# A change to a kernel

A Trainium2 kernel in raw Bass for eight cores. Each change is traced through the code before it is run; then its result is given, and at the end why.

## The inputs

The reference program's inputs, by name, type and shape, before any split over the cores:

~~~text
x: float32 [1, 96, 512, 512]
L0_conv_qkv_w: float32 [288, 96]
L0_conv_qkv_b: float32 [288]
L0_conv_dw_w: float32 [288, 1, 3, 3]
L0_conv_dw_b: float32 [288]
L0_conv_proj_w: float32 [96, 96]
L0_conv_proj_b: float32 [96]
L0_conv_temperature: float32 [6, 1, 1]
L0_conv_rel_bias_table: float32 [225, 6]
L0_ffn_W1: float32 [384, 96]
L0_ffn_b1: float32 [384]
L0_ffn_W2: float32 [96, 384]
L0_ffn_b2: float32 [96]
~~~

## The kernel

This version passes the check below. Parts that the changes do not touch are left out, as marked.

~~~python
import concourse.bass as bass
from concourse import mybir
from contextlib import ExitStack
FP32, FP16, FP8 = mybir.dt.float32, mybir.dt.float16, mybir.dt.float8e5
ALU, ACT, AX = mybir.AluOpType, mybir.ActivationFunctionType, mybir.AxisListType
CORES = 8
WS = 8
NP = WS * WS
NW = 8
PX = NW * NP
NQ = PX // 128
STEPS = (0, -1, 1)
XB = 4
CB = 2
OB = 2
def qkv_row_order(C, PC):
    rows = [range(0, C), range(2 * C, 2 * C + PC), range(C, 2 * C), range(2 * C + PC, 2 * C + 2 * PC),
            range(2 * C + 2 * PC, 3 * C)]
    return [i for r in rows for i in r]
def metaformer_block_kernel(nc, x_chan, x_pix, conv_rows, dw_taps, matrices, rel_table, out):
    N, C = x_chan.shape[0], x_chan.shape[1]
    HEADS = rel_table.shape[0]
    HD = C // HEADS
    PAIRS = HEADS // 2
    PC = 2 * HD
    KA = C + 1
    CONV = 3 * C
    WIDE = 2 * 128
    DY = 3 * CONV
    E = 128 - C
    KR = 3 * E + 6
    MT = (matrices.shape[1] - 128 - NW // 2 * PC - 7 - NP - C) // (1 + 128 + C)
    HID = MT * 128
    SIDE = 2 * WS - 1
    REL_RUN = (WS - 1) * SIDE + WS
    TILE_M = [C + PC, C + PC, PC]
    ctx = ExitStack()
    with ctx:
        ctx.enter_context(nc.allow_non_contiguous_dma(reason="small weights and the bias table"))
        def sb(name, shape, dt=FP32):
            return ctx.enter_context(nc.sbuf_tensor(name, shape, dt))
        def sem(name):
            return ctx.enter_context(nc.semaphore(name))
        mats = sb("mats", [128, matrices.shape[1]])
        at = 0
        def part(rows, cols):
            nonlocal at
            at += cols
            return mats[0:rows, at - cols:at]
        ident = part(128, 128)
        head_mask = part(C, NW // 2 * PC)
        row_parity, col_parity = part(C, 2), part(128, 2)
        edge_rows = part(128, NP)[3 * E:KR, :]
        proj_bias, temp_col, b2_col, b1_col = part(C, 1), part(C, 1), part(C, 1), part(128, MT)
        projT, w1_f = part(C, C), part(C, HID)
        w2_f = part(128, MT * C)
        eps = sb("eps", [128, 2, NQ])
        rows = sb("rows", [128, 3, C + 11])
        dw_all = sb("dw_all", [KA, 3, DY])
        row_max = sb("row_max", [128, 3, 3])
        row_scale = sb("row_scale", [128, 3])
        row_inv = sb("row_inv", [128, 3])
        unscale = sb("unscale", [128, 3])
        w_scaled = sb("w_scaled", [128, 3, KA])
        b_scaled = sb("b_scaled", [128, 3, KA])
        wT = sb("wT", [KA, CONV])
        folded = sb("folded", [KA, 3, DY])
        fold_hi = sb("fold_hi", [KA, 3, DY], FP16)
        fold_lo = sb("fold_lo", [KA, 3, DY], FP16)
        conv_a = sb("conv_a", [128, 3, DY], FP16)
        conv_b = sb("conv_b", [128, 3, DY], FP16)
        conv_r = sb("conv_r", [KR, DY], FP16)
        w1T = sb("w1T", [C, HID], FP8)
        w2T = sb("w2T", [128, MT * C], FP8)
        b1_q, b2_q = sb("b1_q", [128, MT], FP8), sb("b2_q", [C, 1], FP8)
        b1_f, b2_f = sb("b1_f", [128, MT]), sb("b2_f", [C, 1])
        rel_rows = sb("rel_rows", [128, HEADS, WS * SIDE])
        rel_max = sb("rel_max", [128, HEADS])
        rel_shift = sb("rel_shift", [128, HEADS, NP])
        rel_exp = sb("rel_exp", [128, HEADS, NP])
        rel_bias = rel_rows[:, :, :].rearrange("p r (a b) -> p r a b", b=SIDE)[:, :, ::-1, WS - 1::-1]
        xc = sb("xc", [C, CB, PX])
        xp = sb("xp", [128, XB, NQ, C])
        ln_st, ln_mv = sb("ln_st", [128, 2, NQ, 6]), sb("ln_mv", [128, 2, NQ, 2])
        ln_var, ln_log, ln_y, ln_ta, ln_tb, ln_r, ln_nb = (
            sb(f"ln_{n}", [128, 2, NQ]) for n in ("var", "log", "y", "ta", "tb", "r", "nb"))
        xn = [sb("xn1", [128, NQ, C]), sb("xn2", [128, NQ, C], FP8)]
        ident_q = sb("ident_q", [128, 128], FP8)
        x1_pix = sb("x1_pix", [128, NQ, C])
        xa = sb("xa", [128, 2, PX], FP16)
        xb = sb("xb", [128, 2, PX], FP16)
        xr = sb("xr", [KR, 2, PX], FP16)
        qv_sb = sb("qv_sb", [C + PC, 2, PX])
        kv_sb = sb("kv_sb", [C + PC, 2, PX])
        v2_sb = sb("v2_sb", [NW // 2 * PC, 2, 2 * NP])
        v_sb = sb("v_sb", [C, 2, PX])
        qk_sq = sb("qk_sq", [C, 2, PX])
        qk_ss = sb("qk_ss", [C, 2, NW])
        qk_cl = sb("qk_cl", [C, 2, NW])
        qk_ln = sb("qk_ln", [C, 2, NW])
        qk_y = sb("qk_y", [C, 2, NW])
        qk_ta = sb("qk_ta", [C, 2, NW])
        qk_tb = sb("qk_tb", [C, 2, NW])
        qk_r = sb("qk_r", [C, 2, NW])
        qn = sb("qn", [C, 2, PX])
        kn = sb("kn", [C, PX])
        kx = sb("kx", [C, 2, NW, 2, NP])
        qT = sb("qT", [128, NW // 2, C])
        kT = sb("kT", [128, NW // 2, C])
        p_sp = sb("p_sp", [128, 2, PAIRS, NW // 2, 2, NP])
        z_sp = sb("z_sp", [128, PAIRS, NW // 2, 2])
        rz_sp = sb("rz_sp", [128, NW // 2, PAIRS, 2])
        vn = sb("vn", [128, NW // 2, C])
        g_ch = sb("g_ch", [C, NW, PC])
        gm_ch = sb("gm_ch", [C, NW])
        gs_ch = sb("gs_ch", [C, NW, PC])
        e_ch = sb("e_ch", [C, NW, PC])
        z_ch = sb("z_ch", [C, NW])
        rz_ch = sb("rz_ch", [C, NW])
        a_ch = sb("a_ch", [C, NW, PC])
        aT_ch = sb("aT_ch", [C, 2, NW, PC])
        u_sb = sb("u_sb", [C, PX])
        att_sb = sb("att_sb", [C, PX])
        x1 = sb("x1", [C, 2, PX])
        x2q = sb("x2q", [C, PX], FP8)
        h16 = sb("h16", [128, MT, PX], FP16)
        hb16 = sb("hb16", [128, MT, PX], FP16)
        hq = sb("hq", [128, MT, PX], FP8)
        f16 = sb("f16", [C, PX], FP16)
        fb16 = sb("fb16", [C, PX], FP16)
        o_sb = sb("o_sb", [C, OB, PX])
        conv_ps = [ctx.enter_context(nc.psum_tensor(f"conv_ps{j}", [128, PX], FP32)) for j in range(3)]
        turn_ps = ctx.enter_context(nc.psum_tensor("turn_ps", [128, 2, 512], FP32))
        wide_ps = ctx.enter_context(nc.psum_tensor("wide_ps", [128, 3, 512], FP32))
# ... lines 135 to 146 left out
        names = ("cva cvb cvc qv kv v2 qsq ksq qss kss qkcl qkln qky qkta qktb qkr qn kn "
                 "tq tk qT kT sp p_sp z_sp rz_sp gps g_ch gm_ch gs_ch "
                 "pb e_ch z_ch rz_ch a_ch aT_ch vps vn ups u0 u1 attps att_sb yps x1 x2ps x2q hps h16 hb16 hq fps f16 "
                 "fb16 out xps1 xh_hi xh_lo xT2 xs2").split()
        names += "st1 st2 mv1 mv2 lnvar lnlog lny lnta lntb lnr lnnb xn1 xn2".split()
        done = {n: sem("s_" + n) for n in names}
        def after(eng, name, unit, per=1):
            if 0 <= unit < N:
                eng.wait_ge(done[name], (unit + 1) * per)
        def after_latest(eng, *steps):
            for step in steps:
                if 0 <= step[1] < N:
                    return after(eng, *step)
        def live(unit):
            return 0 <= unit < N
        LAG = 5
        def after_set(eng, name, u):
            eng.wait_ge(done[name], u + 1)
        def sides(u):
            return slice(0 if live(u) else 1, 2 if live(u - LAG) else 1)
        PARTS = [STEPS[i] + 1 for i in range(3)]
        UPPER_MOVES = 2
        MOVES = 8
        BIAS_MOVES = 3
        THIRDS = 5
        PARTED = HEADS
        def parted(eng, unit):
            if 0 <= unit < N:
                eng.wait_ge(s_kx[unit % 2], 16 * PARTED * (unit // 2 + 1))
        V_PARTS = 2 + NW // 2
        def gathered(eng, unit):
            if 0 <= unit < N:
                eng.wait_ge(s_v[unit % 2], 16 * V_PARTS * (unit // 2 + 1))
        ROW = WS * 2
        def by_pair(ap):
            return ap.rearrange("p (i r m) -> p i r m", r=WS, m=ROW)
        def unpaired(ap):
            return ap.rearrange("p (i n h) -> p i h n", n=NP, h=2)
        def both_heads():
            return wide_ps[0:C, 0:2, :].rearrange("p h (i a n) -> p (h i) a n", a=2, n=NP)
        def by_half(ap):
            return ap.rearrange("p (i h n) -> p i h n", n=NP, h=2)
        def per_window(ap):
            return ap.rearrange("p (w n) -> p w n", n=NP)
        SLOTS = range(-5, N - 3)
        LAST_SLOTS = range(N - 3, N + 2)
        def units(t):
            return t + 5, t + 4, t + 3, t + 2, t + 1, t, t - 1, t - 2
        def last_units(t):
            return units(t)[3:]
        FILLS = 5
        PREPS = 6
        TURNS = 6
        block = ctx.enter_context(nc.Block())
        @block.sync
        def _(sp):
            def load_pix(u):
                if live(u):
                    after(sp, "xn1", u - XB, NQ)
                    sp.dma_start(xp[:, u % XB, :, :], x_pix[u]).then_inc(s_xp[u % XB], 16)
            def load_chan(u):
                if live(u):
                    after(sp, "x1", u - CB)
                    sp.dma_start(xc[:, u % CB, :], x_chan[u]).then_inc(s_xc[u % CB], 16)
            def part_heads(n):
                after(sp, "kn", n)
                after(sp, "sp", n - 2, PAIRS)
                for h in range(HEADS):
                    rows_h = slice(h * HD, (h + 1) * HD)
                    sp.dma_start(kx[rows_h, n % 2, :, h % 2, :], per_window(kn[rows_h, :])).then_inc(s_kx[n % 2], 16)
            def gather_v(n):
                after(sp, "qv", n)
                after(sp, "v2", n)
                after(sp, "kv", n)
                after(sp, "vps", n - 2)
                side = n % 2
                sp.dma_start(v_sb[0:PC, side, :], qv_sb[C:C + PC, side, :]).then_inc(s_v[side], 16)
                for i in range(NW // 2):
                    sp.dma_start(v_sb[2 * PC:C, side, i * 2 * NP:(i + 1) * 2 * NP],
                                 v2_sb[i * PC:(i + 1) * PC, side, :]).then_inc(s_v[side], 16)
                sp.dma_start(v_sb[PC:2 * PC, side, :], kv_sb[C:C + PC, side, :]).then_inc(s_v[side], 16)
            def move_thirds(a):
                after(sp, "xh_hi", a)
                side = a % 2
                sp.dma_start(xa[C:128, side, :], xa[E:2 * E, side, :]).then_inc(s_thirds[side], 16)
                sp.dma_start(xb[C:128, side, :], xa[0:E, side, :]).then_inc(s_thirds[side], 16)
                for dy in STEPS:
                    r0, r1 = max(0, -dy), WS - max(0, dy)
                    sp.dma_start(by_pair(xr[(dy + 1) * E:(dy + 2) * E, side, :])[:, :, r0:r1, :],
                                 by_pair(xa[2 * E:C, side, :])[:, :, r0 + dy:r1 + dy, :]).then_inc(s_thirds[side], 16)
# ... lines 237 to 280 left out
        def _(act):
            act.dma_start(mats[:, :], matrices).then_inc(s_mats, 16)
            nc.scalar.preload_act_table_set("natural_log_exp_and_others")
            for half in range(2):
                for rn in range(WS):
                    p0 = half * NP + rn * WS
                    act.dma_start(
                        rel_rows[p0:p0 + WS, :, 0:REL_RUN],
                        bass.AP(rel_table.tensor, rn * SIDE,
                                [[1, WS], [SIDE * SIDE, HEADS], [1, REL_RUN]])).then_inc(s_rel, 16)
            def normalise(g):
                after_set(act, "lnnb", g + LAG)
                after(act, "x2ps", g - 1)
                for j in range(NQ):
                    nc.scalar.activation(xn[1][:, j, :], x1_pix[:, j, :], ACT.Identity, bias=ln_nb[:, 1, j:j + 1],
                                         scale=ln_r[:, 1, j:j + 1], saturate=False).then_inc(done["xn2"], 1)
            def guess(u):
                i = sides(u)
                after_set(act, "lnvar", u)
                nc.scalar.activation(ln_log[:, i, :], ln_var[:, i, :], ACT.Ln).then_inc(done["lnlog"], 1)
                after_set(act, "lnlog", u)
                nc.scalar.activation(ln_y[:, i, :], ln_log[:, i, :], ACT.Exp, scale=-0.5).then_inc(done["lny"], 1)
            act.wait_ge(s_turned, TURNS)
            nc.scalar.activation(wT[:, :], turn_ps[0:KA, 0, 0:CONV], ACT.Copy).then_inc(s_wT, 1)
            act.wait_ge(s_fill, FILLS)
            guess(0)
            for i, dy in enumerate(PARTS):
                act.wait_ge(s_fold, i + 1)
                nc.scalar.activation(fold_hi[:, dy, :], folded[:, dy, :], ACT.Copy).then_inc(s_hi, 1)
            def evacuate(u, j, dst, name):
                gathered(act, u - 2)
                nc.scalar.activation(by_half(dst[:, u % 2, :]), unpaired(conv_ps[j][:, :]), ACT.Copy,
                                     scale=unscale[:, j:j + 1]).then_inc(done[name], 1)
            def square(u, j, sq_name, sum_name):
                after(act, sum_name, u - 1)
                nc.scalar.activation(qk_sq[:, j, :], conv_ps[j][0:C, :], ACT.Square,
                                     scale=unscale[0:C, j:j + 1]).then_inc(done[sq_name], 1)
            def evacuate_v2(c):
                after(act, "cvc", c)
                gathered(act, c - 2)
                nc.scalar.activation(v2_sb[:, c % 2, :].rearrange("p (h n) -> p h n", h=2),
                                     conv_ps[2][:, 0:2 * NP].rearrange("p (n h) -> p h n", h=2), ACT.Copy,
                                     scale=unscale[:, 2:3]).then_inc(done["v2"], 1)
            def spatial_exp(s, r):
                act.wait_ge(done["sp"], s * PAIRS + r + 1)
                nc.scalar.activation(p_sp[:, s % 2, r, :, :, :].rearrange("p w a n -> p (w a n)"), wide_ps[:, r, :],
                                     ACT.Exp).then_inc(done["p_sp"], 1)
            def weighted_v(m):
                after(act, "ups", m)
                nc.scalar.activation(per_window(u_sb), both_heads()[:, :, 0, :], ACT.Copy, scale=row_parity[:, 0:1])\
                   .then_inc(done["u0"], 1)
            def guess_norms(n):
                after(act, "qkcl", n)
                nc.scalar.activation(qk_ln[:, :, :], qk_cl[:, :, :], ACT.Ln).then_inc(done["qkln"], 1)
                after(act, "qkln", n)
                nc.scalar.activation(qk_y[:, :, :], qk_ln[:, :, :], ACT.Exp, scale=-0.5)\
                  .then_inc(done["qky"], 1)
            def spatial_exps(s):
                after(act, "ups", s - 2)
                after(act, "z_sp", s - 2)
                for r in range(PAIRS):
                    spatial_exp(s, r)
            def channel_exp(s):
                after(act, "gs_ch", s)
                nc.scalar.activation(e_ch[:, :, :], gs_ch[:, :, :], ACT.Exp).then_inc(done["e_ch"], 1)
            def attended(m):
                after(act, "attps", m)
                nc.scalar.activation(att_sb[:, :], conv_ps[2][0:C, :], ACT.Copy).then_inc(done["att_sb"], 1)
            def eight_bits(g, bank):
                after(act, "x2ps", g)
                nc.scalar.activation(x2q[:, :], conv_ps[bank][0:C, :], ACT.Copy, saturate=False)\
                  .then_inc(done["x2q"], 1)
            def hidden_sums(g):
                after(act, "hps", g)
                nc.scalar.activation(h16[:, :, :], wide_ps[:, :, :], ACT.Copy).then_inc(done["h16"], 1)
            def turned_qk(n):
                after(act, "tq", n)
                nc.scalar.activation(qT[:, :, :].rearrange("p a c -> p (a c)"), turn_ps[:, 0, 0:NQ * C],
                                     ACT.Copy).then_inc(done["qT"], 1)
                after(act, "tk", n)
                nc.scalar.activation(kT[:, :, :].rearrange("p a c -> p (a c)"), turn_ps[:, 1, 0:NQ * C],
                                     ACT.Copy).then_inc(done["kT"], 1)
            def hidden_bits(g):
                after(act, "hb16", g, MT)
                nc.scalar.activation(hq[:, :, :], hb16[:, :, :], ACT.Copy, saturate=False)\
                  .then_inc(done["hq"], 1)
            def attended_pixels(m):
                after(act, "xT2", m)
                nc.scalar.activation(x1_pix[:, :, :].rearrange("p j c -> p (j c)"), conv_ps[2][:, 0:NQ * C],
                                     ACT.Copy).then_inc(done["xs2"], 1)
            def network_sums(g, bank):
                after(act, "fps", g)
                after(act, "fb16", g - 1)
                nc.scalar.activation(f16[:, :], bank[0:C, :], ACT.Copy).then_inc(done["f16"], 1)
            for t in SLOTS:
                b, a, c, n, s, m, g, f = units(t)
                if live(n):
                    after(act, "cvb", n)
                    evacuate(n, 1, kv_sb, "kv")
                    square(n, 1, "ksq", "kss")
                if live(c):
                    evacuate_v2(c)
                if live(g):
                    normalise(g)
                if live(n):
                    guess_norms(n)
                if live(f):
                    network_sums(f, wide_ps[:, 2, :])
                if live(m):
                    weighted_v(m)
                if live(g):
                    eight_bits(g, 2)
                if live(a):
                    after(act, "xps1", a)
                    nc.scalar.activation(xa[0:C, a % 2, :], conv_ps[1][0:C, :], ACT.Copy)\
                      .then_inc(done["xh_hi"], 1)
                if a == 0:
                    act.wait_ge(s_lo, 3)
                    for dy in range(3):
                        act.dma_start(conv_r[3 * E + 3 + dy:3 * E + 4 + dy, :], fold_lo[C:KA, dy, :])\
                           .then_inc(s_bias, 16)
                if live(c):
                    after(act, "cva", c)
                    evacuate(c, 0, qv_sb, "qv")
                    square(c, 0, "qsq", "qss")
                if live(m):
                    attended(m)
                if live(s):
                    spatial_exps(s)
                    channel_exp(s)
# ... lines 411 to 423 left out
            for t in LAST_SLOTS:
# ... lines 425 to 432 left out
                if live(f):
                    network_sums(f, conv_ps[0])
                if live(n):
                    guess_norms(n)
# ... lines 437 to 457 left out
        def _(dve):
            dve.wait_ge(s_rows, 16)
            for i, cols in enumerate((slice(0, KA), slice(C + 2, C + 11), slice(C + 1, C + 2))):
                last = nc.vector.tensor_reduce(row_max[:, :, i], rows[:, :, cols], AX.X, ALU.max,
                                               apply_absolute_value=True)
            last.then_inc(s_prep, 1)
            dve.wait_ge(s_prep, 1)
# ... lines 465 to 484 left out
            def statistics(i, u, src):
                for j in range(NQ):
                    nc.vector.bn_stats(ln_st[:, i - 1, j, :], src(j)).then_inc(done[f"st{i}"], 1)
                after(dve, f"st{i}", u, NQ)
                for j in range(NQ):
                    nc.vector.bn_aggr(ln_mv[:, i - 1, j, :], ln_st[:, i - 1, j, :]).then_inc(done[f"mv{i}"], 1)
            def variances(u):
                i = sides(u)
                after(dve, "mv1", u, NQ)
                after(dve, "mv2", u - LAG, NQ)
                nc.vector.tensor_tensor(ln_var[:, i, :], ln_mv[:, i, :, 1], eps[:, i, :], ALU.add)\
                  .then_inc(done["lnvar"], 1)
# ... lines 497 to 516 left out
            def lower_input(a):
                after(dve, "xh_hi", a)
                nc.vector.tensor_tensor(xb[0:C, a % 2, :], conv_ps[1][0:C, :], xa[0:C, a % 2, :],
                                        ALU.subtract).then_inc(done["xh_lo"], 1)
            def sum_squares(n, half, sq_name, name):
                after(dve, sq_name, n)
                nc.vector.tensor_reduce(qk_ss[:, half, :].rearrange("p (i h) -> p i h", h=2),
                                        unpaired(qk_sq[:, half, :]), AX.X, ALU.add).then_inc(done[name], 1)
            def refine_all(u):
                for step in range(4):
                    refine(u + LAG, step)
# ... lines 528 to 540 left out
            def unit_norm(n, j, dst, src, name):
                nc.vector.tensor_tensor(per_window(dst), per_window(src[0:C, n % 2, :]),
                                        qk_r[:, j, :].unsqueeze(2).to_broadcast([C, NW, NP]),
                                        ALU.mult).then_inc(done[name], 1)
            def fold(i, dy):
                def tiles(ap):
                    return ((ap[:, 0:3 * WIDE], 0, WIDE), (ap[:, 3 * WIDE:DY], WIDE, CONV))
# ... lines 548 to 552 left out
                if i == 0:
                    last.then_inc(s_middle, 1)
                    dve.wait_ge(s_middle, 1)
                    for dst, o0, o1 in tiles(folded[:, dy, :]):
                        centre = dst[:, o1 - o0:2 * (o1 - o0)]
                        last = nc.vector.tensor_tensor(centre, centre, turn_ps[0:KA, 1, o0:o1], ALU.add)
                last.then_inc(s_fold, 1)
            def lower_half(i, dy):
                dve.wait_ge(s_hi, i + 1)
                nc.vector.tensor_tensor(fold_lo[:, dy, :], folded[:, dy, :], fold_hi[:, dy, :], ALU.subtract)\
                  .then_inc(s_lo, 1)
            def setup_between(b, s):
                if b == 0:
# ... lines 566 to 568 left out
                    dve.wait_ge(s_taps, 16 * 2)
                    for i, dy in enumerate(PARTS):
                        fold(i, dy)
                        if i < 2:
                            refine(0, 2 * i)
                            refine(0, 2 * i + 1)
                    for i, dy in enumerate(PARTS):
                        lower_half(i, dy)
                    dve.wait_ge(s_mats, 16)
# ... lines 578 to 583 left out
                if b == 1:
# ... lines 585 to 594 left out
                    nc.vector.tensor_copy(b2_q[:, :], b2_col, saturate=False).then_inc(s_ffn, 1)
                    nc.vector.tensor_copy(w1T[:, :], w1_f, saturate=False)
                    nc.vector.tensor_copy(w2T[:, :], w2_f, saturate=False).then_inc(s_ffn, 1)
                    dve.wait_ge(s_ffn, 2)
# ... lines 599 to 603 left out
            def clamp_squares(n):
                after(dve, "kss", n)
                nc.vector.tensor_scalar(qk_cl[:, :, :], qk_ss[:, :, :], 1e-24, None, ALU.max)\
                  .then_inc(done["qkcl"], 1)
            def scale_scores(s):
                after(dve, "gps", s)
                nc.vector.scalar_tensor_tensor(
                    g_ch[:, :, :].rearrange("p (h w) c -> p h (w c)", h=2), turn_ps[0:C, :, 0:NW // 2 * PC],
                    temp_col, head_mask.unsqueeze(1).to_broadcast([C, 2, NW // 2 * PC]),
                    ALU.mult, ALU.add).then_inc(done["g_ch"], 1)
            def channel_max(s):
                after(dve, "g_ch", s)
                nc.vector.tensor_reduce(gm_ch[:, :], g_ch[:, :, :], AX.X, ALU.max).then_inc(done["gm_ch"], 1)
            def norm_q(n):
                after(dve, "sp", n - 2, PAIRS)
                after(dve, "tq", n - 2)
                after(dve, "qkr", n)
                unit_norm(n, 0, qn[:, n % 2, :], qv_sb, "qn")
            def norm_k(n):
                after(dve, "tk", n - 1)
                parted(dve, n - 1)
                unit_norm(n, 1, kn[:, :], kv_sb, "kn")
            def shift_scores(s):
                after(dve, "gm_ch", s)
                nc.vector.tensor_tensor(gs_ch[:, :, :], g_ch[:, :, :],
                                        gm_ch[:, :].unsqueeze(2).to_broadcast([C, NW, PC]),
                                        ALU.subtract).then_inc(done["gs_ch"], 1)
            def channel_sums(s):
                after(dve, "e_ch", s)
                nc.vector.tensor_reduce(z_ch[:, :], e_ch[:, :, :], AX.X, ALU.add).then_inc(done["z_ch"], 1)
            def channel_inverse(s):
                after(dve, "z_ch", s)
                nc.vector.reciprocal(rz_ch[:, :], z_ch[:, :]).then_inc(done["rz_ch"], 1)
            def channel_weights(s):
                after(dve, "rz_ch", s)
                nc.vector.tensor_tensor(a_ch[:, :, :], e_ch[:, :, :],
                                        rz_ch[:, :].unsqueeze(2).to_broadcast([C, NW, PC]),
                                        ALU.mult).then_inc(done["a_ch"], 1)
            def add_input(m):
                after(dve, "yps", m)
                dve.wait_ge(s_xc[m % CB], 16 * (m // CB + 1))
                after(dve, "out", m - 2)
                nc.vector.scalar_tensor_tensor(x1[:, m % 2, :], conv_ps[2][0:C, :], proj_bias,
                                               xc[:, m % CB, :], ALU.add, ALU.add).then_inc(done["x1"], 1)
            def hidden_bias(g):
                after(dve, "h16", g)
                for j in range(MT):
                    nc.vector.tensor_scalar(hb16[:, j, :], h16[:, j, :], b1_f[:, j:j + 1], 0.0,
                                            ALU.add, ALU.max).then_inc(done["hb16"], 1)
            def spatial_sums(s):
                after(dve, "pb", s, PAIRS)
                nc.vector.tensor_reduce(z_sp[:, :, :, :].rearrange("p r w a -> p (r w a)"),
                                        p_sp[:, s % 2, :, :, :, :].rearrange("p r w a n -> p (r w a) n"), AX.X, ALU.add)\
                  .then_inc(done["z_sp"], 1)
            def turn_weights(s):
                after(dve, "a_ch", s)
                nc.vector.transpose(aT_ch[:, s % 2, :, :].rearrange("p w c -> p (w c)"),
                                    a_ch[:, :, :].rearrange("p w d -> p (w d)")).then_inc(done["aT_ch"], 1)
            def spatial_inverse(s):
                after(dve, "z_sp", s)
                nc.vector.reciprocal(rz_sp[:, :, :, :], z_sp[:, :, :, :].rearrange("p r w a -> p w r a"))\
                  .then_inc(done["rz_sp"], 1)
            def statistics_2(m):
                after(dve, "xs2", m)
                statistics(2, m, lambda j: x1_pix[:, j, :])
            def divide_v(s):
                after(dve, "rz_sp", s)
                after(dve, "vps", s)
                nc.vector.tensor_tensor(
                    vn[:, :, :].rearrange("p w (h d) -> p (w h) d", d=HD),
                    turn_ps[:, 0, 0:NQ * C].rearrange("p (h d) -> p h d", d=HD),
                    rz_sp[:, :, :, :].rearrange("p w r a -> p (w r a)").unsqueeze(2)
                    .to_broadcast([128, NW // 2 * HEADS, HD]), ALU.mult).then_inc(done["vn"], 1)
            def second_heads(m):
                after(dve, "u0", m)
                nc.vector.scalar_tensor_tensor(per_window(u_sb), both_heads()[:, :, 1, :], row_parity[:, 1:2],
                                               per_window(u_sb), ALU.mult, ALU.add).then_inc(done["u1"], 1)
            def network_bias(g):
                after(dve, "f16", g)
                after(dve, "out", g - 1)
                nc.vector.tensor_scalar(fb16[:, :], f16[:, :], b2_f[:, 0:1], None, ALU.add)\
                  .then_inc(done["fb16"], 1)
# ... lines 686 to 781 left out
        def _(pool):
            fills = ((b_scaled[:, :, :], 0.0), (eps[:, 0, :], 1e-6), (eps[:, 1, :], 1e-5),
                     (xr[0:3 * E, :, :], 0.0), (kx[:, :, :, :, :], 0.0))
            for i, (dst, value) in enumerate(fills):
                nc.gpsimd.memset(dst, value).then_inc(s_fill, 1)
                pool.wait_ge(s_fill, i + 1)
            def normalise(u):
                after_set(pool, "lnnb", u)
                for j in range(NQ):
                    nc.gpsimd.tensor_scalar(xn[0][:, j, :], xp[:, u % XB, j, :], ln_r[:, 0, j:j + 1],
                                            ln_nb[:, 0, j:j + 1], ALU.mult, ALU.add).then_inc(done["xn1"], 1)
            def position_bias(s):
                if s == 0:
                    pool.wait_ge(s_rel16, 1)
                for r in range(PAIRS):
                    pool.wait_ge(done["p_sp"], s * PAIRS + r + 1)
                    weights = p_sp[:, s % 2, r, :, :, :].rearrange("p w a n -> p w (a n)")
                    table = rel_exp[:, 2 * r:2 * r + 2, :].rearrange("p a n -> p (a n)")
                    nc.gpsimd.tensor_tensor(weights, weights,
                                            table.unsqueeze(1).to_broadcast([128, NW // 2, 2 * NP]),
                                            ALU.mult).then_inc(done["pb"], 1)
            def add_residual(g):
                after(pool, "fb16", g)
                if g >= OB:
                    pool.wait_ge(s_o[g % OB], 16 * (g // OB))
                nc.gpsimd.tensor_tensor(o_sb[:, g % OB, :], x1[:, g % 2, :], fb16[:, :], ALU.add)\
                  .then_inc(done["out"], 1)
# ... lines 809 to 824 left out
        def _(pe):
            mm = nc.tensor.matmul
            pe.wait_ge(s_mats, 16)
            pe.wait_ge(s_prep, PREPS)
            for i, src in enumerate((w_scaled, b_scaled)):
                for j, rows_j in enumerate(TILE_M):
                    o0 = j * TILE_M[0]
                    nc.tensor.transpose(turn_ps[0:KA, i, o0:o0 + rows_j], src[0:rows_j, j, :],
                                        ident[0:rows_j, 0:rows_j]).then_inc(s_turned, 1)
            def conv(c, j, first, last):
                def cols(dx):
                    return slice((dx + 1) * WIDE + j * 128, (dx + 1) * WIDE + (j + 1) * 128)
                for k in range(first, last + 1):
                    dy, dx = (STEPS[k // 3], STEPS[k % 3]) if k < 9 else (0, STEPS[k - 9])
                    r0, r1, c0, c1 = max(0, -dy), WS - max(0, dy), max(0, -dx), WS - max(0, dx)
                    def grid(ap, dr, dc):
                        return by_pair(ap)[:, :, r0 + dr:r1 + dr, (c0 + dc) * 2:(c1 + dc) * 2]
                    dst = grid(conv_ps[j][:, :], 0, 0)
                    def shifted(x):
                        return grid(x[:, c % 2, :], dy, dx)
                    if k < 9:
                        mm(dst, conv_a[:, dy + 1, cols(dx)], shifted(xa), start=(k == 0), stop=False)
                        mm(dst, conv_b[:, dy + 1, cols(dx)], shifted(xb), start=False, stop=False)
                    else:
                        step = mm(dst, conv_r[:, cols(dx)], shifted(xr), start=False, stop=(k == 11))
                if last == 11:
                    step.then_inc(done[("cva", "cvb")[j]], 1)
            def conv2(c):
                for k in range(12):
                    dy, dx = (STEPS[k // 3], STEPS[k % 3]) if k < 9 else (0, STEPS[k - 9])
                    r0, r1, c0, c1 = max(0, -dy), WS - max(0, dy), max(0, -dx), WS - max(0, dx)
                    cols = slice(3 * WIDE + (dx + 1) * PC, 3 * WIDE + (dx + 2) * PC)
                    if k < 9:
                        both = ((conv_a[:, dy + 1, cols], xa), (conv_b[:, dy + 1, cols], xb))
                    else:
                        both = ((conv_r[:, cols], xr),)
                    for w, x in both:
                        for i in range(NW // 2):
                            def grid(ap, dr, dc):
                                rows = ap.rearrange("p (r m) -> p r m", m=ROW)
                                return rows[:, r0 + dr:r1 + dr, (c0 + dc) * 2:(c1 + dc) * 2]
                            last = mm(grid(conv_ps[2][i * PC:(i + 1) * PC, 0:2 * NP], 0, 0), w,
                                      grid(x[:, c % 2, i * 2 * NP:(i + 1) * 2 * NP], dy, dx),
                                      start=(k == 0 and x is xa), stop=(k == 11))
                last.then_inc(done["cvc"], 1)
            def to_pixels(dst, src):
                for j in range(NQ):
                    last = nc.tensor.transpose(dst[:, j * C:(j + 1) * C], src[:, j * 128:(j + 1) * 128],
                                               ident[0:C, 0:C])
                return last
            def to_channels(dst, src):
                for j in range(NQ):
                    last = nc.tensor.transpose(dst[:, j * 128:(j + 1) * 128], src[:, j, :], ident)
                return last
            def scores(s):
                for w in range(NW):
                    half, col = w % 2 * NP, w // 2 * 2 * NP
                    for r in range(PAIRS):
                        ch = slice(r * PC, (r + 1) * PC)
                        last = mm(wide_ps[half:half + NP, r, col:col + 2 * NP], qn[ch, s % 2, w * NP:(w + 1) * NP],
                                  kx[ch, s % 2, w, :, :].rearrange("p a n -> p (a n)"),
                                  start=True, stop=True)
                        if w == NW - 1:
                            last.then_inc(done["sp"], 1)
            def weigh_v(m):
                after(pe, "vn", m)
                after_latest(pe, ("h16", m - 2), ("p_sp", m, PAIRS))
                for w in range(NW // 2):
                    for r in range(PAIRS):
                        for h in range(2):
                            px = slice(h * NP, (h + 1) * NP)
                            last = mm(wide_ps[r * PC:(r + 1) * PC, h, w * 2 * NP:(w + 1) * 2 * NP],
                                      vn[px, w, r * PC:(r + 1) * PC],
                                      p_sp[px, m % 2, r, w, :, :].rearrange("p a n -> p (a n)"),
                                      start=True, stop=True)
                last.then_inc(done["ups"], 1)
            def channel_scores(s):
                after(pe, "kT", s)
                for i in range(NW // 2):
                    for h in range(2):
                        p = slice(h * NP, (h + 1) * NP)
                        for r in range(PAIRS):
                            ch = slice(r * PC, (r + 1) * PC)
                            last = mm(turn_ps[ch, h, i * PC:(i + 1) * PC], qT[p, i, ch], kT[p, i, ch],
                                      start=True, stop=True)
                last.then_inc(done["gps"], 1)
            def spatial_scores(s):
                after(pe, "u1", s - 1)
                parted(pe, s)
                after(pe, "qn", s)
                scores(s)
            def weigh_channels(m):
                after(pe, "u1", m)
                after(pe, "aT_ch", m)
                if live(m + 3):
                    after(pe, "v2", m + 3)
                    after(pe, "x2q", m - 1)
                else:
                    after(pe, "xs2", m - 1)
                for i in range(NW):
                    w = i % (NW // 2) * 2 + i // (NW // 2)
                    for r in range(PAIRS):
                        ch = slice(r * PC, (r + 1) * PC)
                        last = mm(conv_ps[2][ch, w * NP:(w + 1) * NP], aT_ch[ch, m % 2, i, :],
                                  u_sb[ch, i * NP:(i + 1) * NP], start=True, stop=True)
                last.then_inc(done["attps"], 1)
            def turn_normalised(g, bank):
                after(pe, "xn2", g, NQ)
                if bank == 2:
                    after(pe, "v2", g + 4)
                if bank == 1:
                    after(pe, "ksq", g + 3)
                if g == 0:
                    pe.wait_ge(s_ffn, 1)
                for j in range(NQ):
                    last = mm(conv_ps[bank][0:C, j * 128:(j + 1) * 128], xn[1][:, j, :], ident_q[:, :],
                              start=True, stop=True)
                last.then_inc(done["x2ps"], 1)
            def hidden_layer(g):
                after(pe, "x2q", g)
                after(pe, "p_sp", g + 2, PAIRS)
                if g == 0:
                    pe.wait_ge(s_ffn, 2)
                for j in range(MT):
                    last = mm(wide_ps[:, j, :], w1T[:, j * 128:(j + 1) * 128], x2q[:, :], start=True, stop=True)
                last.then_inc(done["hps"], 1)
            def project(m):
                after(pe, "att_sb", m)
                mm(conv_ps[2][0:C, :], projT, att_sb[:, :], start=True, stop=True).then_inc(done["yps"], 1)
            def turn_qk(n):
                after(pe, "kn", n)
                after(pe, "g_ch", n - 1)
                to_pixels(turn_ps[:, 0, :], qn[:, n % 2, :]).then_inc(done["tq"], 1)
                to_pixels(turn_ps[:, 1, :], kn).then_inc(done["tk"], 1)
            def turn_attended(m):
                after(pe, "x1", m)
                to_pixels(conv_ps[2], x1[:, m % 2, :]).then_inc(done["xT2"], 1)
            def output_layer(g, bank):
                after(pe, "hq", g)
                for j in range(MT):
                    last = mm(bank[0:C, :], w2T[:, j * C:(j + 1) * C], hq[:, j, :],
                              start=(j == 0), stop=(j == MT - 1))
                last.then_inc(done["fps"], 1)
            def turn_v(s):
                after(pe, "kT", s + 1)
                if not live(s + 1):
                    after(pe, "g_ch", s)
                gathered(pe, s)
                to_pixels(turn_ps[:, 0, :], v_sb[:, s % 2, :]).then_inc(done["vps"], 1)
            for t in SLOTS:
                b, a, c, n, s, m, g, f = units(t)
                if live(c):
                    if c == 0:
                        pe.wait_ge(s_edge, 1)
                        pe.wait_ge(s_upper, 16 * UPPER_MOVES)
                        pe.wait_ge(s_w, 16 * MOVES)
                        pe.wait_ge(s_bias, 16 * BIAS_MOVES)
                        after(pe, "xh_lo", c)
                    pe.wait_ge(s_thirds[c % 2], 16 * THIRDS * (c // 2 + 1))
                    after(pe, "xs2", g)
                    conv2(c)
                    after(pe, "qsq", n)
                    conv(c, 0, 0, 4)
                if live(f):
                    output_layer(f, wide_ps[:, 2, :])
                if live(m):
                    weigh_v(m)
                if live(s):
                    channel_scores(s)
                if live(g):
                    turn_normalised(g, 2)
                if live(c):
                    conv(c, 0, 5, 8)
                if live(a):
                    after(pe, "xn1", a, NQ)
                    after(pe, "ksq", n)
                    to_channels(conv_ps[1][0:C, :], xn[0]).then_inc(done["xps1"], 1)
                if live(c):
                    conv(c, 0, 9, 11)
                if live(m):
                    weigh_channels(m)
                if live(s):
                    after(pe, "f16", f)
                    spatial_scores(s)
                if live(n):
                    turn_qk(n)
                if live(m):
                    project(m)
                if live(a):
                    after(pe, "xh_lo", a)
                if live(g):
                    hidden_layer(g)
                if live(c):
                    conv(c, 1, 0, 2)
                if live(m):
                    turn_attended(m)
# ... lines 1021 to 1026 left out
            for t in LAST_SLOTS:
                n, s, m, g, f = last_units(t)
                if live(m):
                    weigh_v(m)
                if live(f):
                    output_layer(f, conv_ps[0])
                if live(s):
                    channel_scores(s)
                if live(m):
                    weigh_channels(m)
                if live(s):
                    spatial_scores(s)
                if live(g):
                    turn_normalised(g, 1)
                if live(n):
                    turn_qk(n)
                if live(s):
                    turn_v(s)
                if live(m):
                    project(m)
                if live(g):
                    hidden_layer(g)
                if live(m):
                    turn_attended(m)
def kernel(x, L0_conv_qkv_w, L0_conv_qkv_b, L0_conv_dw_w, L0_conv_dw_b, L0_conv_proj_w, L0_conv_proj_b,
           L0_conv_temperature, L0_conv_rel_bias_table, L0_ffn_W1, L0_ffn_b1, L0_ffn_W2, L0_ffn_b2):
    import numpy as np
    from concourse.bass_utils import run_bass_kernel_spmd
    x = np.asarray(x)
    _, C, H, Wd = x.shape
    heads = L0_conv_temperature.shape[0]
    hd = C // heads
    pc, hid = 2 * hd, L0_ffn_W1.shape[0]
    mt = hid // 128
    strips = x[0].reshape(C, CORES, H // CORES // WS, WS, Wd // WS // NW, NW, WS)
    strips = strips.transpose(1, 2, 4, 0, 5, 3, 6).reshape(CORES, -1, C, PX)
    by_pair = x[0].reshape(C, CORES, H // CORES // WS, WS, Wd // WS // NW, NW // 2, 2, WS)
    by_pair = by_pair.transpose(1, 2, 4, 0, 5, 3, 7, 6).reshape(CORES, -1, C, NQ, 128)
    by_pixel = by_pair.transpose(0, 1, 4, 3, 2)
    order = qkv_row_order(C, pc)
    by_row = np.concatenate([np.asarray(L0_conv_qkv_w), np.asarray(L0_conv_qkv_b)[:, None],
                             np.asarray(L0_conv_dw_b)[:, None], np.asarray(L0_conv_dw_w).reshape(3 * C, 9)], 1)[order]
    by_row = np.concatenate([by_row, np.zeros((3 * 128 - 3 * C, C + 11), np.float32)])
    conv_rows = np.ascontiguousarray(by_row.reshape(3, 128, C + 11).transpose(1, 0, 2))
    taps = np.asarray(L0_conv_dw_w).reshape(3 * C, 9)[order].T.reshape(3, 3, 3 * C)
    dw_taps = np.concatenate([taps[:, :, :256].reshape(3, -1), taps[:, :, 256:].reshape(3, -1)], 1)
    above = np.arange(NP) >= WS
    inside = np.stack([above, above | True, above[::-1]] * 2)
    edge_rows = np.zeros((128, NP), np.float32)
    edge_rows[C:C + 6] = inside
    row = np.arange(C)
    same_head = (row[:, None] % pc) // hd == np.arange(NW // 2 * pc)[None, :] % pc // hd
    parts = [np.eye(128, dtype=np.float32),
             np.where(same_head, 0.0, -1e30).astype(np.float32),
             np.stack([(row // hd) % 2 == 0, (row // hd) % 2 == 1], 1).astype(np.float32),
             np.stack([np.arange(128) < NP, np.arange(128) >= NP], 1).astype(np.float32),
             edge_rows,
             np.asarray(L0_conv_proj_b)[:, None],
             np.repeat(np.asarray(L0_conv_temperature).reshape(heads, 1), hd, 0),
             np.asarray(L0_ffn_b2)[:, None],
             np.asarray(L0_ffn_b1).reshape(mt, 128).T,
             np.asarray(L0_conv_proj_w).T,
             np.asarray(L0_ffn_W1).T,
             np.asarray(L0_ffn_W2).T.reshape(mt, 128, C).transpose(1, 0, 2).reshape(128, mt * C)]
    matrices = np.concatenate([np.concatenate([p, np.zeros((128 - p.shape[0], p.shape[1]), np.float32)])
                               for p in parts], 1)
    rel_table = np.ascontiguousarray(np.asarray(L0_conv_rel_bias_table).T)
    shared = {"conv_rows": conv_rows, "dw_taps": dw_taps, "matrices": matrices, "rel_table": rel_table}
    per_core = [dict(x_chan=np.ascontiguousarray(strips[i]), x_pix=np.ascontiguousarray(by_pixel[i]), **shared)
                for i in range(CORES)]
    nc = bass.Bass("TRN2", target_bir_lowering=False)
    args = [nc.dram_tensor(n, a.shape, mybir.dt.from_np(a.dtype), kind="ExternalInput").ap()
            for n, a in per_core[0].items()]
    args.append(nc.dram_tensor("out_0", per_core[0]["x_chan"].shape, FP32, kind="ExternalOutput").ap())
    metaformer_block_kernel(nc, *args)
    r = run_bass_kernel_spmd(nc, per_core, core_ids=list(range(CORES)))
    y = np.stack([r.results[i]["out_0"] for i in range(CORES)])
    y = y.reshape(CORES, H // CORES // WS, Wd // WS // NW, C, NW, WS, WS).transpose(3, 0, 1, 5, 2, 4, 6)
    return np.ascontiguousarray(y.reshape(1, C, H, Wd))
~~~

## The check

Each version is built for the chip and then run in the instruction-level simulator with its race detector on. The run must end, and the outputs must be finite and agree with the reference within bounds. A version can fail by a data race, a semaphore race, a deadlock, NaN or inf, wrong values, a read of memory that it has not written, or a refusal by the build. The simulator fills memory that was never written with NaN and refuses most reads of bytes that still belong to an earlier tile. The race detector takes semaphore waits and drains, with what follows from them, as order. Queue order serves between TensorE's matmuls and transposes, except in the row-tile case below; on another engine it does not order a compute instruction's write after an earlier compute instruction's read, whatever the distance. It also counts as data races, when nothing orders them, two engines on one PSUM bank and 32-partition quadrant, reads included; two matmuls from different row tiles of one tiling mode into one bank and quadrant; and two Pool instructions in which different Q7 cores both read or both write the same 16 partitions, the cores being counted from each operand's start partition. A wait on an engine's compute instruction covers its earlier compute instructions. Most reads of SBUF or PSUM bytes last written under another tensor's name are refused, padding included.

## Change 1, to the kernel above

~~~diff
--- before.py
+++ after.py
@@ -29,7 +29,7 @@
     DY = 3 * CONV
     E = 128 - C
     KR = 3 * E + 6
-    MT = (matrices.shape[1] - 128 - NW // 2 * PC - 7 - NP - C) // (1 + 128 + C)
+    MT = (matrices.shape[1] - 128 - NW // 2 * PC - 7 - NP - 2 * C) // (1 + 128 + C)
     HID = MT * 128
     SIDE = 2 * WS - 1
     REL_RUN = (WS - 1) * SIDE + WS
@@ -52,7 +52,7 @@
         row_parity, col_parity = part(C, 2), part(128, 2)
         edge_rows = part(128, NP)[3 * E:KR, :]
         proj_bias, temp_col, b2_col, b1_col = part(C, 1), part(C, 1), part(C, 1), part(128, MT)
-        projT, w1_f = part(C, C), part(C, HID)
+        projT, proj_nextT, w1_f = part(C, C), part(C, C), part(C, HID)
         w2_f = part(128, MT * C)
         eps = sb("eps", [128, 2, NQ])
         rows = sb("rows", [128, 3, C + 11])
@@ -921,12 +921,13 @@
                     after(pe, "x2q", m - 1)
                 else:
                     after(pe, "xs2", m - 1)
-                for i in range(NW):
-                    w = i % (NW // 2) * 2 + i // (NW // 2)
+                for pair in range(NW // 2):
                     for r in range(PAIRS):
                         ch = slice(r * PC, (r + 1) * PC)
-                        last = mm(conv_ps[2][ch, w * NP:(w + 1) * NP], aT_ch[ch, m % 2, i, :],
-                                  u_sb[ch, i * NP:(i + 1) * NP], start=True, stop=True)
+                        for half in range(2):
+                            i, w, to = half * (NW // 2) + pair, 2 * pair + half, (r + half) % PAIRS
+                            last = mm(conv_ps[2][to * PC:(to + 1) * PC, w * NP:(w + 1) * NP], aT_ch[ch, m % 2, i, :],
+                                      u_sb[ch, i * NP:(i + 1) * NP], start=True, stop=True)
                 last.then_inc(done["attps"], 1)
             def turn_normalised(g, bank):
                 after(pe, "xn2", g, NQ)
@@ -950,7 +951,10 @@
                 last.then_inc(done["hps"], 1)
             def project(m):
                 after(pe, "att_sb", m)
-                mm(conv_ps[2][0:C, :], projT, att_sb[:, :], start=True, stop=True).then_inc(done["yps"], 1)
+                for half, rows_in in enumerate((projT, proj_nextT)):
+                    last = mm(by_half(conv_ps[2][0:C, :])[:, :, half, :], rows_in,
+                              by_half(att_sb[:, :])[:, :, half, :], start=True, stop=True)
+                last.then_inc(done["yps"], 1)
             def turn_qk(n):
                 after(pe, "kn", n)
                 after(pe, "g_ch", n - 1)
@@ -1086,6 +1090,7 @@
              np.asarray(L0_ffn_b2)[:, None],
              np.asarray(L0_ffn_b1).reshape(mt, 128).T,
              np.asarray(L0_conv_proj_w).T,
+             np.roll(np.asarray(L0_conv_proj_w).T, pc, axis=0),
              np.asarray(L0_ffn_W1).T,
              np.asarray(L0_ffn_W2).T.reshape(mt, 128, C).transpose(1, 0, 2).reshape(128, mt * C)]
     matrices = np.concatenate([np.concatenate([p, np.zeros((128 - p.shape[0], p.shape[1]), np.float32)])
~~~

### Trace

1. The hunks, in order.
   - The `MT` formula subtracts `2 * C` where it subtracted `C`: it decides MT, and with it HID and every MT-sized shape.
   - `part(...)` carves a new `proj_nextT` [C, C] out of `mats`, between `projT` and `w1_f`.
   - `weigh_channels`: the loops become pair, r, half. The output partitions of `conv_ps[2]` move to quadrant `to = (r + half) % PAIRS`.
   - `project`: one matmul becomes two, each over half the columns of `conv_ps[2]`, with `projT` and then `proj_nextT`. The last one increments `yps`.
   - Host: `np.roll(proj_w.T, pc, axis=0)` is inserted into `parts`.

2. Sizes. `qkv_row_order` covers rows in groups C, PC, C, PC and the rest. `TILE_M = [C + PC, C + PC, PC]` must sum to 3C, so C = 3·PC and PAIRS = 3. `v2_sb` has NW // 2 · PC = 128 partitions, so PC = 32, C = 96, HD = 16, HEADS = 6. `hidden_sums` copies all of `wide_ps` (three banks) into `h16` [128, MT, PX], so MT = 3. PX = 512, so `conv_ps[2]` is 512 fp32 per partition, 2 KiB, exactly one bank.

3. Does the layout of `matrices` still agree? The host columns are 128 + 128 + 2 + 2 + 64 + 3 + 3 + 96 + 96 + 384 + 288 = 1194. The formula gives (1194 - 128 - 128 - 7 - 64 - 192) // 225 = 675 // 225 = 3. The order of the `part` calls is `projT`, `proj_nextT`, `w1_f`, and the host has the same order. `mats` is filled by one DMA, and PE does `pe.wait_ge(s_mats, 16)` before anything else, so the new columns are written under their own name before `project` reads them. Growth is 96 · 4 = 384 bytes per partition, too small to need a sum. This closes.

4. Does the new loop pair the same windows? Old: `w = i % 4 * 2 + i // 4`. New: i = 4·half + pair, w = 2·pair + half. For i = 5, the old form gives w = 3; the new form has pair 1, half 1, w = 3. For i = 7, both give 7. All 24 (window, r) products are still made, and the lhsT and rhs slices still share partitions `ch`. For a fixed w, to runs over 1, 2, 0 when half = 1, so every partition 0 to 95 of every column is written once. Coverage is complete.

5. Are the values put back correctly by `project`? For odd windows, quadrant q of `att_sb` holds the channels of pair (q - 1) mod 3. `np.roll(..., 32, axis=0)` puts row k - 32 of the transposed weights at row k, so quadrant 1 gets the rows of pair 0, and quadrant 0 the rows of pair 2. That is the matching permutation. `by_half` splits columns as (i h n), so half h selects windows 2i + h, which is w's parity. Values close, provided the inputs in PSUM land intact.

6. Is `project` itself sound in PSUM? Both matmuls have K = 96 starting at partition 0, so neither is in a different row tile from the other. Each writes 4 · 64 = 256 columns, disjoint from the other's. The second `start=True` clears the first's written-bits but not its data, and nothing accumulates afterwards. Queue order serves here. `last.then_inc(done["yps"], 1)` sits on the second, once per unit, and the count `add_input` waits for is unchanged. This closes.

7. Row tiles in `weigh_channels`. The operands `aT_ch[ch, ...]` and `u_sb[ch, ...]` start at partition 32r and have K = 32, so the matmul runs in row tile r. M = 32, and the output start partition 32·to gives the column tile. All four starts are legal (0, 32 or 64).
   The first trip, pair = 0, issues in this order:
   - r 0, half 0: row tile 0, quadrant 0, columns 0 to 63
   - r 0, half 1: row tile 0, quadrant 1, columns 64 to 127
   - r 1, half 0: row tile 1, quadrant 1, columns 0 to 63
   - r 1, half 1: row tile 1, quadrant 2, columns 64 to 127
   - r 2, half 0: row tile 2, quadrant 2, columns 0 to 63
   - r 2, half 1: row tile 2, quadrant 0, columns 64 to 127

   Then pair 1 begins with row tile 0 into quadrant 0 again, and pair 3 ends with row tile 2 into quadrant 0, columns 448 to 511.

8. Can the second and third of those be in the array together? Row tile 0 and row tile 1 both write bank `conv_ps[2]`, quadrant 1, back to back. Disjoint columns do not help: the Trainium skill's PSUM page says two TensorE writes from different row tiles of one tiling mode into one bank and quadrant collide, measured with error 1004 or silently wrong sums, and that software must synchronise them. Both matmuls are 32-row by 32-column tiles, so the mode is one.

9. Is there a wait between them? The waits of `weigh_channels` (`u1`, `aT_ch`, `v2`, `x2q` or `xs2`) all stand before the loop. Inside it there is no wait and no increment; only `last.then_inc(done["attps"], 1)` follows the 24th matmul. The check lets queue order serve on TensorE except across row tiles. Nothing orders the pair.

10. Was this present before? In the old loop the output was `conv_ps[2][ch, ...]`, so row tile r wrote only quadrant r and no quadrant had two row tiles. `channel_scores` and `weigh_v` put each 64-row half in its own bank h, and `scores` puts each r in bank r. The separation is therefore lost only in the changed loop.

11. Other accesses around the bank. `attended` waits for `attps` and reads partitions 0 to 95; the increment on the last matmul covers the earlier ones. The `turn_normalised` matmuls ahead of the loop in that bank are read by ACT and awaited through `x2q` of m - 1, which is g. The quadrants touched stay 0 to 2, so no new engine pair appears. No semaphore count changes, so neither deadlock nor a semaphore race arises.

12. Weighing. Layout, permutation and counts hold, so the arithmetic would be right if the writes landed. The fault is the row-tile conflict in `weigh_channels`, met at m = 0, first at r 0, half 1 against r 1, half 0. It does not depend on the schedule, because no wait lies between them. The forecast is a data race reported on the PSUM bank of `conv_ps[2]`.

Verdict before the run: it fails with a data race (chance of passing: 4 in 100).

### Result

The version failed with a data race.

~~~text
PsumBankConflict: PSUM bank conflict (core 0): PE WRITE(conv_ps2) and the earlier PE WRITE(conv_ps2) both use PSUM bank 2, partitions 32-63, and nothing orders them: the earlier instruction is PE instruction #627 and engine PE is only synchronized with PE instructions through #586. PSUM collision: two Tensor Engine matmuls from different row tiles (stationary operands at SBUF partitions 0 and 32, tiling mode 32x32) write the same PSUM bank quadrant (partitions 32-63 and 32-63) without ordering. The PE array runs different row tiles of one tiling mode concurrently; on trn2 this is NRT error 1004 (PSUM_COLLISION) at 4 or more fp32 columns per matmul and silently wrong sums at 1-2 columns.
Prior Instruction I-13105 :  PE Matmult out=[dt.float32@conv_ps2_set+16448:[[512, 32], [1, 64]]] in=[dt.float32@u_sb_set+256:[[512, 32], [1, 64]], dt.float32@aT_ch_set+128:[[512, 32], [1, 32]]] start_tensor_calc=True stop_tensor_calc=True tile_size=(32, 32) tile_position=(0, 32) 
Current Instruction I-13106 :  PE Matmult out=[dt.float32@conv_ps2_set+16384:[[512, 32], [1, 64]]] in=[dt.float32@u_sb_set+16384:[[512, 32], [1, 64]], dt.float32@aT_ch_set+16384:[[512, 32], [1, 32]]] start_tensor_calc=True stop_tensor_calc=True tile_size=(32, 32) tile_position=(32, 32) 
~~~

## Trying a fix

Steps 7 to 9 found this fault: #627 is r 0, half 1 at tile_position (0, 32), and I-13106 is r 1, half 0 at (32, 32), both on partitions 32-63. PE waits reach only #586. All eight banks are named, so a PE wait must part the halves.

~~~diff
--- before.py
+++ after.py
@@ -149,5 +149,5 @@
                  "pb e_ch z_ch rz_ch a_ch aT_ch vps vn ups u0 u1 attps att_sb yps x1 x2ps x2q hps h16 hb16 hq fps f16 "
                  "fb16 out xps1 xh_hi xh_lo xT2 xs2").split()
-        names += "st1 st2 mv1 mv2 lnvar lnlog lny lnta lntb lnr lnnb xn1 xn2".split()
+        names += "st1 st2 mv1 mv2 lnvar lnlog lny lnta lntb lnr lnnb xn1 xn2 att_even".split()
         done = {n: sem("s_" + n) for n in names}
         def after(eng, name, unit, per=1):
@@ -922,12 +922,14 @@
                 else:
                     after(pe, "xs2", m - 1)
-                for pair in range(NW // 2):
-                    for r in range(PAIRS):
-                        ch = slice(r * PC, (r + 1) * PC)
-                        for half in range(2):
+                for half in range(2):
+                    for pair in range(NW // 2):
+                        for r in range(PAIRS):
+                            ch = slice(r * PC, (r + 1) * PC)
                             i, w, to = half * (NW // 2) + pair, 2 * pair + half, (r + half) % PAIRS
                             last = mm(conv_ps[2][to * PC:(to + 1) * PC, w * NP:(w + 1) * NP], aT_ch[ch, m % 2, i, :],
                                       u_sb[ch, i * NP:(i + 1) * NP], start=True, stop=True)
-                last.then_inc(done["attps"], 1)
+                    last.then_inc(done[("att_even", "attps")[half]], 1)
+                    if half == 0:
+                        after(pe, "att_even", m)
             def turn_normalised(g, bank):
                 after(pe, "xn2", g, NQ)
~~~

Within each half every quadrant now has one row tile, and the wait on `att_even` covers all twelve matmuls of half 0 before half 1 starts. Both semaphores gain one per unit, and the new wait needs only earlier PE work, so no deadlock arises. One more semaphore is taken, and its total rests partly on left-out lines. A value error in the split projection could have been hidden, but the permutation and columns agree. Chance of passing: 92 in 100.

The patched version passed the check.

The passing run confirms the cure: the wait on `att_even` puts half 0 before half 1, and the rolled weights give right values; the patched version was not run on a chip. It gives up overlap between the halves, non-conflicting quadrants included. The try's "must part the halves" is too strong: `turn_ps[:, 1, :]` could serve one half after `scale_scores(m + 1)`, if `turn_qk(m + 2)` waited for its reader. The order of the DVE calls that this alternative rests on is left out of the listing.

## Why change 1 failed

The deciding rule stands in the message and in the Trainium skill's PSUM page: different row tiles of one tiling mode run concurrently and may not write one bank and quadrant unordered, disjoint columns included. Before the change, the output slice `conv_ps[2][ch, ...]` tied each row tile to its own quadrant, so no wait was needed.

A chip would be harmed: at 64 columns both sources give error 1004.

The trace in hindsight. The forecast was right, and steps 7 to 9 decided it. Step 7 speaks of "four starts", but its own list holds the three that occur: 0, 32 and 64. The result confirms the derived sizes PC = 32 and 512 columns per row. It does not print the unit; the offsets into `aT_ch` give side 0, so an even m, and m = 0 is likely. The failing run did not reach the arithmetic of the rolled weights in step 5; the patched version keeps that permutation, and its passing run bears the step out.

To carry over. When a change sends small matmuls to other output partitions, list row tile, bank and quadrant for all matmuls that no wait parts: writes from two row tiles of one tiling mode into one bank and quadrant need an order that queue position does not give, even at disjoint columns.
